# A change to a kernel

A Trainium2 kernel in raw Bass. Each change is traced through the code before it is run; then its result is given, and at the end why.

## The inputs

From the reference program:

~~~python
kernel_name = 'mk_metaformer_d4_conv_nhwc128_r4_5825f9'
~~~

The reference program's inputs, by name, type and shape:

~~~text
x: float32 [32, 16, 16, 32]
L0_conv_w_qkv: float32 [32, 384]
L0_conv_w_out: float32 [128, 32]
L0_conv_b_out: float32 [32]
L0_conv_ln_scale: float32 [32]
L0_ffn_sigma: float32 [16]
L0_ffn_phi: float32 [1024, 16]
L0_ffn_M_u: float32 [4, 3, 32, 32]
L0_ffn_M_phi_plus: float32 [4, 16, 32, 32]
L0_ffn_M_phi_minus: float32 [4, 16, 32, 32]
L0_ffn_log_weights: float32 [4]
L0_ffn_gumbel: float32 [4]
L1_conv_Wa1: float32 [32, 16]
L1_conv_ba1: float32 [16]
L1_conv_Wa2: float32 [32, 16]
L1_conv_ba2: float32 [16]
L1_conv_Wb1: float32 [32, 16]
L1_conv_bb1: float32 [16]
L1_conv_Wb2: float32 [32, 16]
L1_conv_bb2: float32 [16]
L1_conv_ln2_g: float32 [16]
L1_conv_ln2_b: float32 [16]
L1_conv_Wg: float32 [32, 32]
L1_conv_bg: float32 [32]
L1_conv_Wz: float32 [16, 32]
L1_conv_bz: float32 [32]
L1_ffn_W: float32 [32, 32]
L1_ffn_V: float32 [32, 32]
L1_ffn_gamma: float32 [32]
L1_ffn_beta: float32 [32]
L2_conv_W: float32 [9, 32, 32]
L2_ffn_gate_w: float32 [16, 32]
L2_ffn_gate_b: float32 [16]
L2_ffn_weight1: float32 [16, 33, 128]
L2_ffn_weight2: float32 [16, 129, 32]
L3_conv_W: float32 [9, 32, 32]
L3_ffn_W: float32 [32, 32]
L3_ffn_V: float32 [32, 32]
L3_ffn_gamma: float32 [32]
L3_ffn_beta: float32 [32]
~~~

## The kernel

This version passes the check below. Parts that the changes do not touch are left out, as marked.

~~~python
import math
from contextlib import ExitStack
import numpy as np
import concourse.bass as bass
from concourse import mybir
F32 = mybir.dt.float32
I32 = mybir.dt.int32
ALU = mybir.AluOpType
ACT = mybir.ActivationFunctionType
AX = mybir.AxisListType.X
P = 128
B, H, W, C = 32, 16, 16, 32
T = H * W
NQ = P // C
G = B // NQ
NT = T // NQ
CH = 4
BANK = G * T // CH
# ... lines 19 to 37 left out
RES = 8
PASS = T // RES
# ... lines 40 to 45 stand in the diff
FI = 1
TURNS = 3
# ... lines 48 to 54 left out
BUSY_BN = (1, 0, 2)
SETTLED = 2.0 ** -20
# ... lines 57 to 82 left out
def build(nc, force_steps=True, **d):
    x, out = d["x"], d["out"]
    with ExitStack() as ctx:
# ... lines 86 to 89 left out
        xQ = sb("xQ", [P, G, T])
        xR = sb("xR", [P, NT, B])
        xN = xR[:, :, :].rearrange("p (g k) c -> p g k c", g=G)
        xn = sb("xn", [P, G * T])
        xnQ = xn[:, :].rearrange("p (g t) -> p g t", g=G)
        xnH = xR[:, :, :].rearrange("p t b -> p (t b)").rearrange("p (h g w) -> p h g w", h=H, g=G)
        sq = sb("sq", [P, 2, BANK])
# ... lines 97 to 99 left out
        N_W, N_FILT, N_RAW = FREQ * 2 * C, (AR + LAGS) * C, FRACS * C * C
# ... lines 101 to 105 left out
        arena = sb("arena", [P, AT_W2 + N_W])
        bank = ctx.enter_context(nc.psum_tensor("bank", [P, 8, BANK], F32))
# ... lines 108 to 115 left out
        centre = c_["centre"]
        mean32 = c_["mean32"]
        ident, ones, quarter = c_["ident"], c_["ones"], c_["quarter"]
# ... lines 119 to 167 left out
        rwt, rvt, rgam, rbet, band = ([c_[f"{n}{i}"] for i in range(2)]
                                      for n in ("rwt", "rvt", "rgam", "rbet", "band"))
# ... lines 170 to 173 left out
        unsettled = sb("unsettled", [1, 2], I32)
        block = ctx.enter_context(nc.Block())
        s = {}
        def S(name):
            if name not in s:
                s[name] = sem(name)
            return s[name]
        def chunkQ(a, j):
            return a[:, 2 * j:2 * j + 2, :]
# ... lines 183 to 186 left out
        def flat(a, j):
            return a[:, j * BANK:(j + 1) * BANK]
        xQf = xQ[:, :, :].rearrange("p g t -> p (g t)")
        xRf = xR[:, :, :].rearrange("p t b -> p (t b)")
        LN_TRI, LN_RNN = 3, 4
        def grid_cols(a, k):
            return a.rearrange("p (n j) -> p n j", j=W)[:, :, 4 * k:4 * k + 4]
        LN_EPS = [LN_CONV, LN_TOK, LN_TOK, LN_CONV, LN_TOK, LN_CONV, LN_TOK, LN_CONV, LN_TOK]
        def ln_at(k):
            return CH * k - (3 if k > 2 else 0)
        def norm_of(i):
            return i // CH if i < ln_at(2) + 1 else (i + 3) // CH
        def var_bank(i):
            if i == ln_at(7):
                return CH - 1
            return [2, 4, 6, 4, 6, 6, 6, 6, 6][norm_of(i)] + i % 2
# ... lines 203 to 208 left out
        def ln_spread(pe, i):
            pe.wait_ge(S("ln_squared"), i + 1)
            if i >= 2:
                pe.wait_ge(S("ln_logged"), i - 1)
            pe.matmul(bank[:, var_bank(i), :], mean32, sq[:, i % 2, :], start=True, stop=True)\
                .then_inc(S("ln_var"), 1)
# ... lines 215 to 222 left out
        def centre_four(pe, k, j, src, qs, signal=True):
            for q in qs:
                for r in range(NQ):
                    last = pe.matmul(bank[C * r:C * r + C, j, q * P:q * P + P], centre[:, C * q:C * q + C],
                                     src[:, r, QT * j:QT * j + QT, :], start=True, stop=True)
            if signal and qs[-1] == NQ - 1:
                last.then_inc(S("ln_centred"), 1)
        def back_bank(i):
            return [0, 7][i]
# ... lines 232 to 255 left out
        def ln_square(act, i):
            act.wait_ge(S("ln_centred"), i + 1)
            if i >= 2:
                act.wait_ge(S("ln_var"), i - 1)
            act.activation(sq[:, i % 2, :], bank[:, centre_bank(i), :], ACT.Square).then_inc(S("ln_squared"), 1)
# ... lines 261 to 286 left out
        def cut(n):
            at[0] += n
            assert at[0] <= (9216 if at[1] is attn_scratch else 24000)
            return at[1][:, at[0] - n:at[0]]
# ... lines 291 to 324 left out
        upd = a_bd.rearrange("p m g i -> p (m g i)")[:, 2048:4096]
        zst = cut(4 * 64).rearrange("p (k n) -> p k n", k=4)
        at[0] = 0
        y_ = cut(G * RES * (PASS + 1)).rearrange("p (h r n g) -> p h r n g", h=2, r=RES, g=HALF)
# ... lines 329 to 334 stand in the diff
        rst = cut(16)
        at[0] = XM_END
        carry = cut(H * 6 * B).rearrange("p (h w b) -> p h w b", h=H, w=6)
# ... lines 338 to 344 left out
        pool_ = cut((E // 2 + 1) * B).rearrange("p (e b) -> p e b", b=B)
        hid = cut(E * B).rearrange("p (two e b) -> p two e b", two=2, b=B)
        moB = cut(4 * C).rearrange("p (j o) -> p j o", o=C)
        assert at[0] + 1024 <= XM_END - G * T
# ... lines 349 to 355 stand in the diff
                return []
            return [2 * at + part if at < FILT_TWICE else FILT_TWICE + at]
        def back(j, q, r):
# ... lines 359 to 382 stand in the diff
            return pool_[64 * par:64 * par + C, 0:E // 2, q:B:NQ].rearrange("p e g -> p g e")
        def pooled_of(q, par):
            return bank[C * q:C * q + C, 0, :].rearrange("p (g m) -> p g m", g=G)[:, :, E * q + par:E * q + E:2]
        def load_x(engine, half, qs):
            gs = slice(G // 2 * half, G // 2 * half + G // 2)
            for q in qs:
                engine.dma_start(xN[C * q:C * q + C, gs, :, :],
                                 x.rearrange("(g q) (h v) w c -> q (h v w) g c", q=NQ, v=1)
                                 [q].rearrange("(r k) g c -> r g k c", k=8)[:, gs]).then_inc(S(f"x_in{half}"), 16)
# ... lines 392 to 425 left out
        def _(pool):
            n = [0]
            def link(ins):
                n[0] += 1
                ins.then_inc(S("pool_step"), 1)
                pool.wait_ge(S("pool_step"), n[0])
# ... lines 432 to 441 left out
            def spread_turn(m):
                pool.wait_ge(S("filt_sb"), m + 1)
                for w_ in (1, 0):
                    to = slice(0, 2 * C if w_ else P)
# ... lines 446 to 448 left out
            for u in range(U):
# ... lines 450 to 452 left out
                if u == 0:
# ... lines 454 to 456 left out
                    pool.sem_inc(S("phi_cols"), 1)
                n_ = u - SCALE_FROM + 1
                if 1 <= n_ < FRACS:
                    pool.wait_ge(S("wm_scaled"), n_ + 1)
                    link(pool.tensor_tensor(wm_raw[:, n_, :], wm_raw[:, n_, :], wm_raw[:, n_ - 1, :], ALU.add))
                if n_ == FRACS - 1:
                    pool.sem_inc(S("wm_seg"), 1)
            pool.wait_ge(S("stu_ps"), 1)
# ... lines 465 to 487 stand in the diff
                    link(pool.memset(pool_[64 * par + C:64 * par + C + 1, :, :], 1.0))
                    link(pool.memset(pool_[64 * par:64 * par + C, E // 2, :], 0.0))
                def diagonal(j):
                    pool.wait_ge(S("moe_sum"), j + 1)
                    link(pool.tensor_scalar(share_d[:, j, :], ident, mo[:, 8 + j:9 + j], None, ALU.mult))
                    pool.sem_inc(S("share_d"), 1)
                for j in range(4):
# ... lines 495 to 501 stand in the diff
                               sq[:, 0, :].rearrange("p (r n) -> p r n", r=NQ), ALU.add).then_inc(S("x_back"), 1)
        @block.tensor
        def _(pe):
            mm = pe.matmul
            def full(ps, lhsT, rhs):
                return mm(ps, lhsT, rhs, start=True, stop=True)
            def keep_busy(n, k, cols=BANK):
                for _ in range(n):
                    full(bank[:, k, 0:cols], ident, consts[:, 0:cols])
# ... lines 511 to 523 left out
            def filters(m):
# ... lines 525 to 530 left out
                two = [slice(64 * half, 64 * half + 64) for half in range(2)]
# ... lines 532 to 805 left out
            ln_spread(pe, ln_at(LN_RNN) + 3)
            def last_rows(to, by, onto=True):
                for r in range(NQ):
                    for q in range(NQ):
# ... lines 810 to 816 stand in the diff
                pe.wait_ge(S("bn_mean_in"), i + 1)
                full(bank[:, 4, 0:1], quarter, mv[:, 0:1]).then_inc(S("bn_mean"), 1)
# ... lines 819 to 890 stand in the diff
                    ln_spread(pe, ln_at(k))
                centre_at(1, range(2, NQ))
                centre_at(2)
                def rows_back(j, rs_):
# ... lines 895 to 898 left out
                    if rs_[-1] == NQ - 1:
                        last.then_inc(S("back_ps"), 1)
                def centre_next(j):
                    pe.wait_ge(S("x_back"), CH * i + j + 1)
                    ln_centre(pe, ln_at(k + 1) + j, four_rows(x4, j))
                for h in range(1, H):
                    pe.wait_ge(S("row_done"), H * i + h)
# ... lines 906 to 912 left out
                    elif j >= 0 and turn == 3:
                        centre_next(j)
# ... lines 915 to 921 stand in the diff
                    else:
                        ln_spread(pe, ln_at(k) + (h + 1) // 2)
                if i == 1:
                    wx(1, k + 1, 0)
                pe.wait_ge(S("row_done"), H * (i + 1))
                last_rows(3, centre).then_inc(S("ln_centred"), 1)
                ln_spread(pe, ln_at(k + 1) + 2)
# ... lines 929 to 935 stand in the diff
                else:
                    keep_busy(BUSY_LOGITS, 5)
            def experts():
# ... lines 939 to 943 left out
                pe.wait_ge(S("x_back"), CH)
# ... lines 945 to 952 left out
                def turn_shares(j):
# ... lines 954 to 957 left out
                    for h in range(2):
                        to = bank[:, 4 if (j, h) == (3, 1) else 4 + j, T + h * P:T + (h + 1) * P]
# ... lines 960 to 996 left out
                for half in range(2):
                    pe.wait_ge(S("eo_bd"), half + 1)
                    for g in range(4 * half, 4 * half + 4):
                        rows = slice(64 * (g % 2), 64 * (g % 2) + 64)
# ... lines 1001 to 1011 stand in the diff
            def link(ins):
                n[0] += 1
                ins.then_inc(S("act_step"), 1)
                act.wait_ge(S("act_step"), n[0])
            def lnexp():
                act.preload_act_table_set("natural_log_exp_and_others")
# ... lines 1018 to 1043 left out
            def a_k(u):
# ... lines 1045 to 1047 left out
                for g in range(2):
                    last = act.activation(kE[:, u % 2, g * T:(g + 1) * T], bank[:, 0, g * T:(g + 1) * T], ACT.Exp,
                                          bias=nkm[:, 2 * u + g:2 * u + g + 1],
# ... lines 1051 to 1157 left out
            def sigmoids():
                act.preload_act_table_set("sigmoid_and_others")
# ... lines 1160 to 1162 left out
            def blocks_of_a(gs):
                for g in gs:
                    ins = act.activation(a_bd[:, :, g, :], a_s.rearrange("p (m i) -> p m i", i=16), ACT.Copy,
                                         scale=par16[:, g:g + 1])
# ... lines 1167 to 1178 left out
            for k in range(2):
                act.wait_ge(S("z_cols"), k + 1)
                act.activation(flat(z_cols, k), bank[:, 4 + k, :], ACT.Copy).then_inc(S("z_cols_sb"), 1)
                if k == 0:
                    lnexp()
            for k in range(2):
                act.wait_ge(S("z_c"), k + 1)
                act.activation(flat(zq, k), flat(zc, k), ACT.Square).then_inc(S("z_sq"), 1)
            for k in range(2):
                act.wait_ge(S("z_var"), k + 1)
                of_half = slice(32 * k, 32 * k + 32)
                link(act.activation(zst[:, 2, of_half], zst[:, 1, of_half], ACT.Ln, bias=LN_TOK, scale=1.0 / CT))
                act.activation(zst[:, 3, of_half], zst[:, 2, of_half], ACT.Exp, scale=-0.5).then_inc(S("z_rstd"), 1)
            for k in range(2):
# ... lines 1193 to 1255 stand in the diff
                        ln_square(act, ln_at(k) + j)
                    ln_rstd(act, ln_at(k) + j)
# ... lines 1258 to 1263 left out
                    ln_rstd(act, ln_at(k + 1) + j)
                if i == 0:
# ... lines 1266 to 1272 stand in the diff
                act.activation(ex[:, j, :], bank[:, 4 + j, 0:T], ACT.Exp,
                               bias=mo[:, 52 + j:53 + j], accum_out=mo[:, 4 + j:5 + j]).then_inc(S("moe_exp"), 1)
# ... lines 1275 to 1299 left out
            act.wait_ge(S("expert_ps"), HID_PS)
            act.activation(hid[:, :, :, :], bank[:, 2:4, :].rearrange("p two (e k b) -> p two e k b", k=2, b=B)[:, :, :, 0, :], ACT.Gelu)\
# ... lines 1302 to 1308 stand in the diff
            n = [0]
            def link(ins):
                n[0] += 1
                ins.then_inc(S("dve_step"), 1)
                dve.wait_ge(S("dve_step"), n[0])
# ... lines 1314 to 1346 left out
            def v_k(u):
                dve.wait_ge(S("k_ps"), u + 1)
                dve.tensor_reduce(out=nkm[:, 2 * u:2 * u + 2],
                                  in_=bank[:, 0, :].rearrange("p (g t) -> p g t", g=2),
                                  axis=AX, op=ALU.max, negate=True).then_inc(S("k_max"), 1)
            def v_q(u):
                dve.wait_ge(S("q_ps"), u + 1)
                link(dve.tensor_reduce(out=qm[:, u % 2, :], in_=bank[:, 2, :].rearrange("p (k r) -> p k r", r=32),
                                       axis=AX, op=ALU.max, negate=True, apply_transpose=True))
# ... lines 1356 to 1499 left out
            dve.tensor_tensor(bz2[:, :], bank[:, 6, 0:1], bz, ALU.add).then_inc(S("bz2"), 1)
# ... lines 1501 to 1504 left out
            dve.tensor_scalar(wz[:, :, :], wz[:, :, :], g2, None, ALU.mult).then_inc(S("wz_g"), 1)
            for k in range(2):
                dve.wait_ge(S("z_rstd"), k + 1)
                dve.wait_ge(S("z_c"), k + 1)
                dve.tensor_tensor(of_rows(flat(zn, k)), of_rows(flat(zc, k)), spread_rows(zst[:, 3, :], k), ALU.mult)\
                    .then_inc(S("z_n"), 1)
            dve.wait_ge(S("gate"), 1)
# ... lines 1512 to 1521 stand in the diff
                dve.wait_ge(S("ln_rstd"), n + 1)
                dve.tensor_tensor(flat(xn, k), bank[:, k, :], rs[:, n % 2, :], ALU.mult).then_inc(S("ln_applied"), 1)
# ... lines 1524 to 1530 left out
            statistics(0, 0)
# ... lines 1532 to 1538 stand in the diff
                dve.wait_ge(S("bn_mean_in"), i + 1)
                dve.wait_ge(S("bn_mean"), i + 1)
                link(dve.tensor_tensor(rst[:, 1:2], mv[:, 0:1], bank[:, 4, 0:1], ALU.subtract))
                dve.scalar_tensor_tensor(out=rst[:, 2:3], in0=rst[:, 1:2], scalar=rst[:, 1:2], in1=mv[:, 1:2],
                                         op0=ALU.mult, op1=ALU.add).then_inc(S("bn_var_in"), 1)
                link(dve.tensor_copy(rst[:, 0:1], bank[:, 4, 0:1]))
                dve.wait_ge(S("bn_rstd"), i + 1)
# ... lines 1546 to 1597 stand in the diff
                def add_back(j):
# ... lines 1599 to 1605 stand in the diff
                    dve.wait_ge(S("ln_rstd"), n + 1)
                    if i == 0:
                        to = tokens(xmQ, j).rearrange("p g (n r) -> p r n g", r=NQ)
                        of, by = (a.rearrange("p (r n g) -> p r n g", r=NQ, g=G) for a in (bank[:, j, :], rs[:, n % 2, :]))
                    else:
                        to, of, by = flat(xm, j), bank[:, j, :], rs[:, n % 2, :]
                    dve.tensor_tensor(to, of, by, ALU.mult).then_inc(S("ln_applied"), 1)
                for h in range(1, H):
                    dve.wait_ge(S("row_ps"), (H - 1) * i + h)
                    dve.scalar_tensor_tensor(out=carry[:, h, 1:5, :],
                                             in0=bank[:, 4 + h % 2, 0:P].rearrange("p (w b) -> p w b", b=B), scalar=0.0,
                                             in1=xn[:, h * P:(h + 1) * P].rearrange("p (w b) -> p w b", b=B),
                                             op0=ALU.max, op1=ALU.add).then_inc(S("row_done"), 1)
# ... lines 1619 to 1632 left out
            def experts():
# ... lines 1634 to 1678 left out
                for half in range(2):
                    js = slice(2 * half, 2 * half + 2)
                    dve.tensor_tensor(moD[:, js, :, :],
                                      moB[:, js, :].rearrange("p j (m o) -> p j m o", m=1).to_broadcast([P, 2, 4, C]),
                                      moM[:, js, :].rearrange("p j (m o) -> p j m o", o=1).to_broadcast([P, 2, 4, C]),
                                      ALU.mult).then_inc(S("eo_bd"), 1)
                dve.wait_ge(S("moe_ps"), 4)
                dve.wait_ge(S("x_back"), CH)
                for j in range(CH):
                    for half in range(2):
# ... lines 1689 to 1699 stand in the diff
    f = np.float32
# ... lines 1701 to 1777 left out
~~~

## The check

Each version is built for the chip and then run in the instruction-level simulator with its race detector on. The run must end, and the outputs must be finite and agree with the reference within bounds. A version can fail by a data race, a semaphore race, a deadlock, NaN or inf, wrong values, a read of memory that it has not written, or a refusal by the build. The simulator fills memory that was never written with NaN and refuses most reads of bytes that still belong to an earlier tile.

## Change 1, to the kernel above

~~~diff
--- before.py
+++ after.py
@@ -40,6 +40,11 @@
 HALF = G // 2
 STEPS = 17
 LAST_RES = (STEPS - 1) % RES
+RES0 = NQ
+PASS0 = T // RES0
+STEPS0 = 3 * RES0
+CHAINS0 = [(0, H // 2), (H // 2, H)]
+EARLY0 = RES0 + 1
 HT = T // 2
 FREQ = HT
 LAGS = T // 4
@@ -329,6 +334,9 @@
         z_ = cut(G * T).rearrange("p (h r n g) -> p h r n g", h=2, r=RES, g=HALF)
         y_old = cut(PASS * G).rearrange("p (h n g) -> p h n g", h=2, g=HALF)
         moved = cut(2)
+        y4 = arena[:, 0:RES0 * (PASS0 + 1) * G].rearrange("p (r n g) -> p r n g", r=RES0, g=G)
+        z4 = z_.rearrange("p h r n g -> p (h r n g)").rearrange("p (r n g) -> p r n g", r=RES0, g=G)
+        y4_old = cut(PASS0 * G).rearrange("p (n g) -> p n g", g=G)
         yT = cut(2 * G * PASS).rearrange("p (k g c) -> p k g c", k=2, g=G)
         bst = cut(CH * 6).rearrange("p (k n) -> p k n", n=6)
         mv = cut(2)
@@ -349,7 +357,7 @@
         moD = cut(4 * P).rearrange("p (j m o) -> p j m o", j=4, m=4)
         moM = cut(16).rearrange("p (j m) -> p j m", j=4)
         share_d = cut(4 * P).rearrange("p (j n) -> p j n", j=4)
-        ln_src = {0: lambda j: chunkQ(xQ, j), LN_RNN: lambda j: grid_cols(xQf, j)}
+        ln_src = {0: lambda j: chunkQ(xQ, j), LN_RNN: lambda j: flat(xRf, j)}
         def filter_turn(i, part):
             at = i - FILT_FROM
             if not 0 <= at < C // 2 - FILT_TWICE or (at >= FILT_TWICE and part):
@@ -359,24 +367,30 @@
             return xQ[C * q:C * q + C, :, TC * j + r:TC * j + TC:NQ]
         def before(h, r):
             return y_[:, h, RES - 1, 0:PASS, :] if r == 0 else y_[:, h, r - 1, 1:PASS + 1, :]
-        xs, x4 = (a.rearrange("p (r m g) -> p r m g", r=NQ, g=G) for a in (xRf, xQf))
+        x4 = xQf.rearrange("p (r m g) -> p r m g", r=NQ, g=G)
+        def grid4(a, hs):
+            return a.rearrange("p (h k) g -> p h k g", k=NQ)[:, slice(*hs)]
+        def of_residue(a, r):
+            return a.rearrange("p (k r h g) -> p r h k g", k=CH, r=RES0, g=G)[:, r]
+        def blocks0(c):
+            return NQ * CHAINS0[c][0], NQ * CHAINS0[c][1]
+        def place0(c, s):
+            return bank[:, 4 + 2 * c + s % 2, T * (s % RES0 // 2):T * (s % RES0 // 2) + T]
         def four_rows(a, j):
             return a[:, :, QT * j:QT * j + QT, :]
-        def state_sum(r):
-            return (xs[:, r % NQ, r // NQ::2, :].rearrange("p n (h g) -> p h n g", h=2),
-                    xQ[:, :, r:T:RES].rearrange("p (h g) n -> p h n g", h=2),
-                    y_[:, :, r, 1:PASS + 1, :])
+        def state_sum(r, hs=(0, H)):
+            return (grid4(x4[:, r], hs), of_residue(xRf, r)[:, slice(*hs)], grid4(y4[:, r, 1:PASS0 + 1, :], hs))
         def store(engine, q, ks, done):
             engine.dma_start(out.rearrange("(g q) h w c -> q (h w) g c", q=NQ)[q]
                              .rearrange("(r k) g c -> r g k c", k=RES)[:, :, ks],
                              xN[C * q:C * q + C, :, ks, :]).then_inc(S(done), 16)
         FIRST_OUT, LAST_OUT = slice(LAST_RES + 1, RES), slice(0, LAST_RES + 1)
         def store_first(engine, qs):
-            engine.wait_ge(S("x_early"), 2 * RES - LAST_RES - 1)
+            engine.wait_ge(S("x_early"), EARLY0 + RES - LAST_RES - 1)
             for q in qs:
                 store(engine, q, FIRST_OUT, "stored")
         def store_last(engine, qs):
-            engine.wait_ge(S("x_early"), 2 * RES)
+            engine.wait_ge(S("x_early"), EARLY0 + RES)
             for q in qs:
                 store(engine, q, LAST_OUT, "stored")
         def pooled_to(q, par):
@@ -465,23 +479,20 @@
             for par in range(2):
                 link(pool.memset(b_s[:, par::2, W * (1 - par):W * (1 - par) + W], 0.0))
             pool.sem_inc(S("b_zero"), 1)
-            def add_states(i):
-                pool.wait_ge(S("x_early"), RES * (i + 1))
-                pool.wait_ge(S("verdict"), i + 1)
-                by_steps = pool.value_load(unsettled[0:1, i:i + 1], min_val=0, max_val=1)
+            def add_states():
+                pool.wait_ge(S("x_early"), EARLY0)
+                pool.wait_ge(S("verdict"), 1)
+                by_steps = pool.value_load(unsettled[0:1, 0:1], min_val=0, max_val=1)
                 with pool.If(by_steps != 0):
-                    pool.wait_ge(S(f"y_step{i}"), T + 1)
-                    for r in range(RES):
-                        pool.tensor_tensor(*state_sum(r), ALU.add).then_inc(S(f"x_again{i}"), 1)
-                        pool.wait_ge(S(f"x_again{i}"), r + 1)
+                    pool.wait_ge(S("y_step0"), T + 1)
+                    for r in range(RES0):
+                        pool.tensor_tensor(*state_sum(r), ALU.add).then_inc(S("x_again0"), 1)
+                        pool.wait_ge(S("x_again0"), r + 1)
             pool.wait_ge(S("x_tri"), CH)
-            def guess(i):
-                for h in range(2):
-                    link(pool.memset(y_[:, h, RES - 1, 1:PASS + 1, :], 0.5))
-                    link(pool.memset(y_[:, h, RES - 1, 0:1, :], 0.0))
-                pool.sem_inc(S("y_guess"), 1)
-            guess(0)
-            add_states(0)
+            link(pool.memset(y4[:, RES0 - 1, 1:PASS0 + 1, :], 0.5))
+            link(pool.memset(y4[:, RES0 - 1, 0:1, :], 0.0))
+            pool.sem_inc(S("y_guess"), 1)
+            add_states()
             def experts():
                 pool.wait_ge(S("ln_applied"), ln_at(7))
                 for par in range(2):
@@ -495,7 +506,10 @@
                     diagonal(j)
             experts()
             pool.wait_ge(S("x_moe"), 2 * CH)
-            guess(1)
+            for h in range(2):
+                link(pool.memset(y_[:, h, RES - 1, 1:PASS + 1, :], 0.5))
+                link(pool.memset(y_[:, h, RES - 1, 0:1, :], 0.0))
+            pool.sem_inc(S("y_guess"), 1)
             pool.wait_ge(S("x_back"), 2 * CH - 1)
             pool.wait_ge(S("back_sb"), 1)
             pool.tensor_tensor(four_rows(x4, 3).rearrange("p r n g -> p r (n g)"), four_rows(x4, 3).rearrange("p r n g -> p r (n g)"),
@@ -810,7 +824,7 @@
                         last = mm(bank[C * q:C * q + C, to, r * P:(r + 1) * P], by[:, C * r:C * r + C],
                                   carry[:, H - NQ:H, 1:5, G * q:G * q + G], start=not onto, stop=True, skip_group_check=onto)
                 return last
-            def rnn(i, k):
+            def moments(i, k):
                 for j in range(WX_EARLY[i], CH):
                     wx(i, k, j)
                 keep_busy(BUSY_BN[0], 7)
@@ -819,72 +833,95 @@
                 keep_busy(BUSY_BN[1], 7)
                 pe.wait_ge(S("bn_var_in"), i + 1)
                 full(bank[:, 5, 0:1], quarter, rst[:, 2:3]).then_inc(S("bn_var"), 1)
-                if i == 0:
-                    keep_busy(BUSY_BN[2], 7)
-                else:
-                    last_rows(back_bank(1), ident, onto=False).then_inc(S("back_ps"), 1)
-                    keep_busy(BUSY_BN[0], 6)
+            def first_centre(k):
+                centre_four(pe, k, 0, x4, range(NQ), signal=False)
+                centre_four(pe, k, 1, x4, range(0, 2))
+            def rnn0(k):
+                moments(0, k)
+                keep_busy(BUSY_BN[2], 7)
+                pe.wait_ge(S("y_guess"), 1)
+                for s_ in range(STEPS0):
+                    r = s_ % RES0
+                    for c in range(2):
+                        n0, n1 = blocks0(c)
+                        if s_ > 0:
+                            pe.wait_ge(S("step_y0"), 2 * (s_ - 1) + c + 1)
+                        pe.wait_ge(S("seeded"), 2 * s_ + c + 1)
+                        last_y = y4[:, RES0 - 1, n0:n1, :] if r == 0 else y4[:, r - 1, 1 + n0:1 + n1, :]
+                        mm(place0(c, s_), rvt[0], last_y, start=False, stop=True, skip_group_check=True)\
+                            .then_inc(S("step_ps0"), 1)
+                pe.wait_ge(S("x_early"), RES0)
+                centre_four(pe, k + 1, 0, x4, range(NQ))
+                pe.wait_ge(S("settled_rows"), 1)
+                full(bank[0:1, 3, 0:1], moved[:, 1:2], ones[:, 0:1]).then_inc(S("settled_sum"), 1)
+                centre_four(pe, k + 1, 1, x4, range(0, 2))
+                ln_spread(pe, ln_at(k + 1))
+                pe.wait_ge(S("verdict"), 1)
+                by_steps = pe.value_load(unsettled[0:1, 0:1], min_val=0, max_val=1)
+                with pe.If(by_steps != 0):
+                    for r in range(RES0):
+                        last = full(bank[:, 4 + r, :], rwt[0], of_residue(xn[:, :], r))
+                    last.then_inc(S("v_step0"), 1)
+                    with pe.Fori(0, PASS0) as n4:
+                        for r in range(RES0):
+                            pe.wait_ge(S("y_step0"), n4 * RES0 + (r + 1))
+                            mm(bank[:, 2 + r % 2, 0:G], ident, z4[:, r, bass.ds(n4, 1), :], start=True, stop=False)
+                            y_at = y4[:, RES0 - 1, bass.ds(n4, 1), :] if r == 0 else y4[:, r - 1, bass.ds(n4 + 1, 1), :]
+                            mm(bank[:, 2 + r % 2, 0:G], rvt[0], y_at, start=False, stop=True).then_inc(S("v_step0"), 1)
+                    pe.wait_ge(S("x_again0"), RES0)
+                    first_centre(k + 1)
+                    full(bank[0:1, 3, 0:1], moved[:, 1:2], ones[:, 0:1]).then_inc(S("v_step0"), 1)
+                    pe.wait_ge(S("y_step0"), T + 2)
+                    full(bank[:, var_bank(ln_at(k + 1)), :], mean32, sq[:, ln_at(k + 1) % 2, :]).then_inc(S("v_step0"), 1)
+            def rnn1(k):
+                moments(1, k)
+                last_rows(back_bank(1), ident, onto=False).then_inc(S("back_ps"), 1)
+                keep_busy(BUSY_BN[0], 6)
                 def place(s, h):
                     return bank[:, 4 + h + 2 * (s % 2), 0:PASS * HALF]
                 def drive(s, h):
                     mm(place(s, h), ident, z_[:, h, s % RES, :, :], start=True, stop=False)
-                pe.wait_ge(S("bn_rstd"), i + 1)
-                pe.wait_ge(S("y_guess"), i + 1)
-                pe.wait_ge(S("z_in"), RES * i + 1)
-                for h in range(2):
-                    drive(0, h)
+                pe.wait_ge(S("bn_rstd"), 2)
+                pe.wait_ge(S("y_guess"), 2)
                 for s_ in range(STEPS):
                     for h in range(2):
                         if s_ > 0:
-                            pe.wait_ge(S(f"step_y{i}{h}"), s_)
-                        mm(place(s_, h), rvt[i], before(h, s_ % RES), start=False, stop=True)\
-                            .then_inc(S(f"step_ps{i}{h}"), 1)
+                            pe.wait_ge(S(f"step_y1{h}"), s_)
+                        else:
+                            pe.wait_ge(S("z_in"), h + 1)
+                            drive(0, h)
+                        mm(place(s_, h), rvt[1], before(h, s_ % RES), start=False, stop=True).then_inc(S(f"step_ps1{h}"), 1)
                         if s_ + 1 < STEPS:
                             if s_ + 1 < RES:
-                                pe.wait_ge(S("z_in"), RES * i + s_ + 2)
-                            if (i, s_, h) == (1, 0, 1):
+                                pe.wait_ge(S("z_in"), 2 * (s_ + 1) + h + 1)
+                            if (s_, h) == (0, 1):
                                 pe.wait_ge(S("back_sb"), 1)
                             drive(s_ + 1, h)
-                if i == 0:
-                    pe.wait_ge(S("x_early"), RES)
-                    centre_four(pe, k + 1, 0, xs, range(NQ))
-                pe.wait_ge(S("settled_rows"), i + 1)
+                pe.wait_ge(S("settled_rows"), 2)
                 full(bank[0:1, 3, 0:1], moved[:, 1:2], ones[:, 0:1]).then_inc(S("settled_sum"), 1)
-                if i == 0:
-                    centre_four(pe, k + 1, 1, xs, range(0, 2))
-                    ln_spread(pe, ln_at(k + 1))
-                pe.wait_ge(S("verdict"), i + 1)
-                by_steps = pe.value_load(unsettled[0:1, i:i + 1], min_val=0, max_val=1)
+                pe.wait_ge(S("verdict"), 2)
+                by_steps = pe.value_load(unsettled[0:1, 1:2], min_val=0, max_val=1)
                 with pe.If(by_steps != 0):
                     with pe.Fori(0, PASS) as n8:
                         for r in range(RES):
                             mm(bank[:, 6 + r % 2, 0:G], ident, z_[:, :, r, bass.ds(n8, 1), :], start=True, stop=False)
-                            pe.wait_ge(S(f"y_step{i}"), n8 * RES + (r + 1))
+                            pe.wait_ge(S("y_step1"), n8 * RES + (r + 1))
                             y_at = y_[:, :, RES - 1, bass.ds(n8, 1), :] if r == 0 else y_[:, :, r - 1, bass.ds(n8 + 1, 1), :]
-                            mm(bank[:, 6 + r % 2, 0:G], rvt[i], y_at, start=False, stop=True).then_inc(S(f"v_step{i}"), 1)
-                    if i == 1:
-                        pe.wait_ge(S("y_step1"), T + 1)
-                        for r in range(RES):
-                            if r >= 1:
-                                pe.wait_ge(S("rows_again"), r)
-                            for g in range(G):
-                                to = bank[0:PASS, 4 + g // HALF, (g % HALF) * P:(g % HALF + 1) * P]
-                                mm(to, y_[:, g // HALF, r, 1:PASS + 1, g % HALF], ident, start=True, stop=False)
-                                last = mm(to, x4[:, r % NQ, r // NQ::2, g], ident, start=False, stop=True)
-                            last.then_inc(S("sums_again"), 1)
-                    if i == 0:
-                        pe.wait_ge(S("x_again0"), RES)
-                        centre_four(pe, k + 1, 0, xs, range(NQ), signal=False)
-                        centre_four(pe, k + 1, 1, xs, range(0, 2))
-                        full(bank[0:1, 3, 0:1], moved[:, 1:2], ones[:, 0:1]).then_inc(S("v_step0"), 1)
-                        pe.wait_ge(S("y_step0"), T + 2)
-                        full(bank[:, var_bank(ln_at(k + 1)), :], mean32, sq[:, ln_at(k + 1) % 2, :]).then_inc(S("v_step0"), 1)
+                            mm(bank[:, 6 + r % 2, 0:G], rvt[1], y_at, start=False, stop=True).then_inc(S("v_step1"), 1)
+                    pe.wait_ge(S("y_step1"), T + 1)
+                    for r in range(RES):
+                        if r >= 1:
+                            pe.wait_ge(S("rows_again"), r)
+                        for g in range(G):
+                            to = bank[0:PASS, 4 + g // HALF, (g % HALF) * P:(g % HALF + 1) * P]
+                            mm(to, y_[:, g // HALF, r, 1:PASS + 1, g % HALF], ident, start=True, stop=False)
+                            last = mm(to, x4[:, r % NQ, r // NQ::2, g], ident, start=False, stop=True)
+                        last.then_inc(S("sums_again"), 1)
             def scan(i, k):
-                x_in = [xs, x4][i]
                 def centre_at(j, qs=range(NQ)):
                     if i == 1:
                         pe.wait_ge(S("x_moe"), 2 * j + 2)
-                    centre_four(pe, k, j, x_in, qs)
+                    centre_four(pe, k, j, x4, qs)
                 if i == 1:
                     centre_at(0)
                     centre_at(1, range(0, 2))
@@ -915,7 +952,7 @@
                     elif j >= 1:
                         ln_spread(pe, ln_at(k + 1) + j - 1)
                         if j == 2:
-                            mm(bank[:, 3, :], centre, four_rows(x_in, 3), start=True, stop=False, skip_group_check=True)
+                            mm(bank[:, 3, :], centre, four_rows(x4, 3), start=True, stop=False, skip_group_check=True)
                     elif h == 2:
                         pe.wait_ge(S("ln_logged"), ln_at(k) + 1)
                         centre_at(3)
@@ -929,7 +966,7 @@
                 ln_spread(pe, ln_at(k + 1) + 3)
                 if i == 0:
                     pe.wait_ge(S("ln_applied"), ln_at(k + 1) + 1)
-                    mm(bank[:, back_bank(0), :], ident, four_rows(x_in, 3), start=True, stop=False, skip_group_check=True)
+                    mm(bank[:, back_bank(0), :], ident, four_rows(x4, 3), start=True, stop=False, skip_group_check=True)
                     last_rows(back_bank(0), ident).then_inc(S("back_ps"), 1)
                 if i == 1:
                     wx(1, k + 1, 1)
@@ -1001,11 +1038,11 @@
                         last = full(bank[:, 4 + g % 4, half * T:half * T + T], moD[rows, g // 2, :, :], pm[rows, g // 2, :])
                         if g % 4 >= 2:
                             last.then_inc(S("moe_ps"), 1)
-            rnn(0, 4)
+            rnn0(4)
             scan(0, 5)
             experts()
             scan(1, 7)
-            rnn(1, 8)
+            rnn1(8)
         @block.scalar
         def _(act):
             n = [0]
@@ -1193,63 +1230,84 @@
                 act.wait_ge(S("z_tr"), k + 1)
                 act.activation(flat(zT, k), bank[:, 6 + k, :], ACT.Copy).then_inc(S("z_t"), 1)
             ln_act(act, LN_RNN)
-            def rnn(i, k):
+            def deviation(i):
                 act.wait_ge(S("bn_var"), i + 1)
                 link(act.activation(rst[:, 5:6], bank[:, 5, 0:1], ACT.Ln, bias=LN_TOK))
                 act.activation(rst[:, 6:7], rst[:, 5:6], ACT.Exp, scale=-0.5).then_inc(S("bn_rstd"), 1)
                 sigmoids()
-                if i == 1:
-                    act.wait_ge(S("back_ps"), 2 * CH)
-                    act.activation(sq[:, 0, :], bank[:, back_bank(1), :], ACT.Copy).then_inc(S("back_sb"), 1)
+            def rnn0(k):
+                deviation(0)
+                for s_ in range(STEPS0):
+                    if s_ == STEPS0 - 1:
+                        act.wait_ge(S("y_saved"), 1)
+                    for c in range(2):
+                        n0, n1 = blocks0(c)
+                        act.wait_ge(S("step_ps0"), 2 * s_ + c + 1)
+                        act.activation(y4[:, s_ % RES0, 1 + n0:1 + n1, :], place0(c, s_).rearrange("p (n g) -> p n g", g=G),
+                                       ACT.Sigmoid).then_inc(S("step_y0"), 1)
+                lnexp()
+                ln_square(act, ln_at(k + 1))
+                act.wait_ge(S("verdict"), 1)
+                by_steps = act.value_load(unsettled[0:1, 0:1], min_val=0, max_val=1)
+                with act.If(by_steps != 0):
+                    act.wait_ge(S("x_early"), EARLY0)
+                    act.wait_ge(S("v_step0"), 1)
+                    for r in range(RES0):
+                        link(act.activation(z4[:, r].rearrange("p n g -> p (n g)"), bank[:, 4 + r, :], ACT.Identity,
+                                            bias=rst[:, 10:11], scale=rst[:, 7:8]))
+                    sigmoids()
+                    act.sem_inc(S("y_step0"), 1)
+                    with act.Fori(0, PASS0) as n4:
+                        for r in range(RES0):
+                            act.wait_ge(S("v_step0"), n4 * RES0 + (r + 2))
+                            act.activation(y4[:, r, bass.ds(n4 + 1, 1), :],
+                                           bank[:, 2 + r % 2, 0:G].rearrange("p (n g) -> p n g", n=1),
+                                           ACT.Sigmoid).then_inc(S("y_step0"), 1)
+                    act.wait_ge(S("y_step0"), T + 1)
+                    lnexp()
+                    act.wait_ge(S("v_step0"), T + 2)
+                    act.activation(sq[:, ln_at(k + 1) % 2, :], bank[:, 0, :], ACT.Square).then_inc(S("y_step0"), 1)
+                    act.wait_ge(S("v_step0"), T + 3)
+            def rnn1(k):
+                deviation(1)
+                act.wait_ge(S("back_ps"), 2 * CH)
+                act.activation(sq[:, 0, :], bank[:, back_bank(1), :], ACT.Copy).then_inc(S("back_sb"), 1)
                 for s_ in range(STEPS):
                     if s_ == STEPS - 1:
-                        act.wait_ge(S("y_saved"), i + 1)
+                        act.wait_ge(S("y_kept"), 1)
                     for h in range(2):
-                        act.wait_ge(S(f"step_ps{i}{h}"), s_ + 1)
+                        act.wait_ge(S(f"step_ps1{h}"), s_ + 1)
                         act.activation(y_[:, h, s_ % RES, 1:PASS + 1, :],
                                        bank[:, 4 + h + 2 * (s_ % 2), 0:PASS * HALF].rearrange("p (n g) -> p n g", g=HALF),
-                                       ACT.Sigmoid).then_inc(S(f"step_y{i}{h}"), 1)
-                if i == 1:
-                    store_first(act, (2, 3))
-                else:
-                    lnexp()
-                    ln_square(act, ln_at(k + 1))
-                act.wait_ge(S("verdict"), i + 1)
-                by_steps = act.value_load(unsettled[0:1, i:i + 1], min_val=0, max_val=1)
+                                       ACT.Sigmoid).then_inc(S(f"step_y1{h}"), 1)
+                store_first(act, (2, 3))
+                act.wait_ge(S("verdict"), 2)
+                by_steps = act.value_load(unsettled[0:1, 1:2], min_val=0, max_val=1)
                 with act.If(by_steps != 0):
-                    act.wait_ge(S("x_early"), RES * (i + 1))
-                    if i == 0:
-                        sigmoids()
-                    act.sem_inc(S(f"y_step{i}"), 1)
+                    act.wait_ge(S("x_early"), EARLY0 + RES)
+                    act.sem_inc(S("y_step1"), 1)
                     with act.Fori(0, PASS) as n8:
                         for r in range(RES):
-                            act.wait_ge(S(f"v_step{i}"), n8 * RES + (r + 1))
+                            act.wait_ge(S("v_step1"), n8 * RES + (r + 1))
                             act.activation(y_[:, :, r, bass.ds(n8 + 1, 1), :],
                                            bank[:, 6 + r % 2, 0:G].rearrange("p (h n g) -> p h n g", h=2, n=1),
-                                           ACT.Sigmoid).then_inc(S(f"y_step{i}"), 1)
-                    act.wait_ge(S(f"y_step{i}"), T + 1)
-                    if i == 0:
-                        lnexp()
-                        act.wait_ge(S("v_step0"), T + 1)
-                        act.activation(sq[:, ln_at(k + 1) % 2, :], bank[:, 0, :], ACT.Square).then_inc(S("y_step0"), 1)
-                        act.wait_ge(S("v_step0"), T + 2)
-                    else:
-                        act.wait_ge(S("stored"), 16 * NQ)
-                        for r in range(RES):
-                            act.wait_ge(S("sums_again"), r + 1)
-                            for h in range(2):
-                                for q in range(NQ):
-                                    last = act.activation(
-                                        xN[C * q:C * q + C, HALF * h:HALF * h + HALF, r, :],
-                                        bank[0:PASS, 4 + h, :].rearrange("p (g m) -> p g m", g=HALF)[:, :, C * q:C * q + C],
-                                        ACT.Copy)
-                            last.then_inc(S("rows_again"), 1)
-                        act.wait_ge(S("rows_again"), RES)
-                        for q in range(NQ):
-                            store(act, q, FIRST_OUT, "stored_again")
-                        act.wait_ge(S("stored_again"), 16 * NQ)
-                if i == 1:
-                    act.sem_inc(S("y_final"), 1)
+                                           ACT.Sigmoid).then_inc(S("y_step1"), 1)
+                    act.wait_ge(S("y_step1"), T + 1)
+                    act.wait_ge(S("stored"), 16 * NQ)
+                    for r in range(RES):
+                        act.wait_ge(S("sums_again"), r + 1)
+                        for h in range(2):
+                            for q in range(NQ):
+                                last = act.activation(
+                                    xN[C * q:C * q + C, HALF * h:HALF * h + HALF, r, :],
+                                    bank[0:PASS, 4 + h, :].rearrange("p (g m) -> p g m", g=HALF)[:, :, C * q:C * q + C],
+                                    ACT.Copy)
+                        last.then_inc(S("rows_again"), 1)
+                    act.wait_ge(S("rows_again"), RES)
+                    for q in range(NQ):
+                        store(act, q, FIRST_OUT, "stored_again")
+                    act.wait_ge(S("stored_again"), 16 * NQ)
+                act.sem_inc(S("y_final"), 1)
             def scan(i, k):
                 for j in range(CH):
                     if i or j:
@@ -1266,7 +1324,7 @@
                     act.wait_ge(S("back_ps"), CH)
                     act.activation(four_rows(x4, 3), bank[:, back_bank(0), :].rearrange("p (r n g) -> p r n g", r=NQ, g=G), ACT.Copy)\
                         .then_inc(S("x_back"), 1)
-            rnn(0, 4)
+            rnn0(4)
             scan(0, 5)
             def expert_exp(j):
                 act.wait_ge(S("moe_max"), j + 1)
@@ -1302,7 +1360,7 @@
                 .then_inc(S("hid"), 1)
             lnexp()
             scan(1, 7)
-            rnn(1, 8)
+            rnn1(8)
             store_last(act, (2, 3))
         @block.vector
         def _(dve):
@@ -1512,10 +1570,11 @@
             dve.wait_ge(S("bz2"), 1)
             def add_triangle(k):
                 dve.wait_ge(S("tri_ps"), k + 1)
-                xc = grid_cols(xQf, k)
+                xc = grid_cols(xQf, k).rearrange("p (g h) j -> p j h g", g=G)
                 link(dve.scalar_tensor_tensor(out=flat(upd, k), in0=bank[:, k, :], scalar=bz2[:, :], in1=flat(gate, k),
                                               op0=ALU.add, op1=ALU.mult))
-                dve.tensor_tensor(xc, xc, flat(upd, k).rearrange("p (j n) -> p n j", j=4), ALU.add)\
+                dve.tensor_tensor(flat(xRf, k).rearrange("p (j h g) -> p j h g", j=4, g=G), xc,
+                                  flat(upd, k).rearrange("p (j g h) -> p j h g", j=4, g=G), ALU.add)\
                     .then_inc(S("x_tri"), 1)
             def normalise_cols(k):
                 n = ln_at(LN_RNN) + k
@@ -1532,7 +1591,7 @@
             normalise_cols(2)
             statistics(0, 1)
             normalise_cols(3)
-            def rnn(i, k):
+            def moments(i):
                 for j in range(2, CH):
                     statistics(i, j)
                 dve.bn_aggr(out=mv[:, :], in_=bst[:, :, :]).then_inc(S("bn_mean_in"), 1)
@@ -1546,52 +1605,82 @@
                 link(dve.tensor_tensor(rst[:, 7:8], rst[:, 6:7], rgam[i], ALU.mult))
                 link(dve.scalar_tensor_tensor(out=rst[:, 9:10], in0=rst[:, 7:8], scalar=rst[:, 0:1], in1=rbet[i],
                                               op0=ALU.mult, op1=ALU.subtract))
+            def rnn0(k):
+                moments(0)
+                def seed(c, s_):
+                    hs = slice(*CHAINS0[c])
+                    dve.tensor_scalar(place0(c, s_).rearrange("p (h k g) -> p h k g", k=CH, g=G),
+                                      bank[:, 0:CH, :].rearrange("p k (r h g) -> p r h k g", r=RES0, g=G)[:, s_ % RES0, hs],
+                                      rst[:, 7:8], rst[:, 9:10], ALU.mult, ALU.subtract).then_inc(S("seeded"), 1)
+                seed(0, 0)
+                seed(1, 0)
+                seed(0, 1)
+                dve.wait_ge(S("step_ps0"), 1)
+                seed(1, 1)
+                dve.tensor_scalar(rst[:, 10:11], rst[:, 9:10], -1.0, None, ALU.mult)
+                for s_ in range(STEPS0 - 1):
+                    for c in range(2):
+                        dve.wait_ge(S("step_y0"), 2 * s_ + c + 1)
+                        if s_ + 2 < STEPS0:
+                            seed(c, s_ + 2)
+                    if s_ == 2 * RES0 - 1:
+                        dve.tensor_copy(y4_old[:, :, :], y4[:, s_ % RES0, 1:PASS0 + 1, :]).then_inc(S("y_saved"), 1)
+                    elif s_ >= 2 * RES0:
+                        dve.tensor_tensor(*state_sum(s_ % RES0), ALU.add).then_inc(S("x_early"), 1)
+                def change(n0, n1):
+                    dve.tensor_tensor(y4_old[:, n0:n1, :], y4[:, RES0 - 1, 1 + n0:1 + n1, :], y4_old[:, n0:n1, :], ALU.subtract)\
+                        .then_inc(S("y_saved"), 1)
+                done = 2 * (STEPS0 - 1)
+                dve.wait_ge(S("y_saved"), 1)
+                dve.wait_ge(S("step_y0"), done + 1)
+                dve.tensor_tensor(*state_sum(RES0 - 1, CHAINS0[0]), ALU.add).then_inc(S("x_early"), 1)
+                change(*blocks0(0))
+                dve.wait_ge(S("step_y0"), done + 2)
+                change(*blocks0(1))
+                dve.wait_ge(S("y_saved"), 3)
+                link(dve.tensor_reduce(out=moved[:, 0:1], in_=y4_old.rearrange("p n g -> p (n g)"), axis=AX, op=ALU.max,
+                                       apply_absolute_value=True))
+                dve.tensor_scalar(moved[:, 1:2], moved[:, 0:1], -1.0 if force_steps else SETTLED, None,
+                                  ALU.is_le).then_inc(S("settled_rows"), 1)
+                dve.tensor_tensor(*state_sum(RES0 - 1, CHAINS0[1]), ALU.add).then_inc(S("x_early"), 1)
+                dve.wait_ge(S("settled_sum"), 1)
+                dve.tensor_scalar(unsettled[0:1, 0:1], bank[0:1, 3, 0:1], P - 0.5, None, ALU.is_lt)\
+                    .then_inc(S("verdict"), 1)
+            def rnn1(k):
+                moments(1)
                 for r in range(RES):
                     for h in range(2):
-                        if i == 0:
-                            wx_r = bank[:, r // 4:CH:2, :].rearrange("p k (g n w) -> p n k g w", g=G, w=4)[:, :, :, HALF * h:HALF * h + HALF, r % 4]
-                            z_r = z_[:, h, r, :, :].rearrange("p (n k) g -> p n k g", k=2)
-                        else:
-                            wx_r = bank[:, 0:CH, :].rearrange("p k (a n two g) -> p k a n two g", a=NQ, two=2, g=G)[:, :, r % NQ, :, r // NQ, HALF * h:HALF * h + HALF]
-                            z_r = z_[:, h, r, :, :].rearrange("p (k n) g -> p k n g", k=CH)
-                        last = dve.tensor_scalar(z_r, wx_r, rst[:, 7:8], rst[:, 9:10], ALU.mult, ALU.subtract)
-                    last.then_inc(S("z_in"), 1)
-                if i == 1:
-                    dve.wait_ge(S("x_back"), 2 * CH)
-                    for g in range(G):
-                        for two in range(2):
-                            last = dve.transpose(xN[:, g, NQ * two:NQ * two + NQ, :], x4[:, :, two::2, g])
-                        link(last)
+                        wx_r = bank[:, 0:CH, :].rearrange("p k (a n two g) -> p k a n two g", a=NQ, two=2, g=G)[:, :, r % NQ, :, r // NQ, HALF * h:HALF * h + HALF]
+                        z_r = z_[:, h, r, :, :].rearrange("p (k n) g -> p k n g", k=CH)
+                        dve.tensor_scalar(z_r, wx_r, rst[:, 7:8], rst[:, 9:10], ALU.mult, ALU.subtract).then_inc(S("z_in"), 1)
+                dve.wait_ge(S("x_back"), 2 * CH)
+                for g in range(G):
+                    for two in range(2):
+                        last = dve.transpose(xN[:, g, NQ * two:NQ * two + NQ, :], x4[:, :, two::2, g])
+                    link(last)
                 def add_rows(r):
                     for h in range(2):
                         last = dve.transpose(yT[:, r % 2, HALF * h:HALF * h + HALF, :],
                                              y_[:, h, r, 1:PASS + 1, :].rearrange("p n g -> p g n"))
                     link(last)
                     dve.tensor_tensor(xN[:, :, r, :], xN[:, :, r, :], yT[:, r % 2, :, :], ALU.add).then_inc(S("x_early"), 1)
-                def add_state(r):
-                    if i == 0:
-                        dve.tensor_tensor(*state_sum(r), ALU.add).then_inc(S("x_early"), 1)
-                    else:
-                        add_rows(r)
                 for s_ in range(STEPS - RES - 1, STEPS):
                     for h in range(2):
-                        dve.wait_ge(S(f"step_y{i}{h}"), s_ + 1)
+                        dve.wait_ge(S(f"step_y1{h}"), s_ + 1)
                     if s_ == STEPS - RES - 1:
-                        dve.tensor_copy(y_old[:, :, :, :], y_[:, :, s_ % RES, 1:PASS + 1, :]).then_inc(S("y_saved"), 1)
-                        dve.wait_ge(S("y_saved"), i + 1)
-                    elif s_ < STEPS - 1 or i == 0:
-                        add_state(s_ % RES)
+                        dve.tensor_copy(y_old[:, :, :, :], y_[:, :, s_ % RES, 1:PASS + 1, :]).then_inc(S("y_kept"), 1)
+                        dve.wait_ge(S("y_kept"), 1)
+                    elif s_ < STEPS - 1:
+                        add_rows(s_ % RES)
                 last = (STEPS - 1) % RES
                 link(dve.tensor_tensor(y_old[:, :, :, :], y_[:, :, last, 1:PASS + 1, :], y_old[:, :, :, :], ALU.subtract))
                 link(dve.tensor_reduce(out=moved[:, 0:1], in_=y_old.rearrange("p h n g -> p (h n g)"), axis=AX, op=ALU.max,
                                        apply_absolute_value=True))
                 dve.tensor_scalar(moved[:, 1:2], moved[:, 0:1], -1.0 if force_steps else SETTLED, None,
                                   ALU.is_le).then_inc(S("settled_rows"), 1)
-                dve.wait_ge(S("settled_sum"), i + 1)
-                dve.tensor_scalar(unsettled[0:1, i:i + 1], bank[0:1, 3, 0:1], P - 0.5, None, ALU.is_lt)\
-                    .then_inc(S("verdict"), 1)
-                if i == 1:
-                    add_state(last)
+                dve.wait_ge(S("settled_sum"), 2)
+                dve.tensor_scalar(unsettled[0:1, 1:2], bank[0:1, 3, 0:1], P - 0.5, None, ALU.is_lt).then_inc(S("verdict"), 1)
+                add_rows(last)
             def scan(i, k):
                 ln_apply_rows(dve, k, 0, carry[:, 0, 1:5, :])
                 dve.wait_ge(S("ln_applied"), ln_at(k) + 1)
@@ -1599,7 +1688,7 @@
                     dve.wait_ge(S("back_ps"), CH * i + j + 1)
                     dve.tensor_tensor(four_rows(x4, j).rearrange("p r n g -> p r (n g)"),
                                       bank[:, j, :].rearrange("p (r n) -> p r n", r=NQ),
-                                      four_rows([xs, x4][i], j).rearrange("p r n g -> p r (n g)"), ALU.add)\
+                                      four_rows(x4, j).rearrange("p r n g -> p r (n g)"), ALU.add)\
                         .then_inc(S("x_back"), 1)
                 def normalise(j):
                     n = ln_at(k + 1) + j
@@ -1689,11 +1778,11 @@
                         x_ = four_rows(x4, j)[:, :, :, 4 * half:4 * half + 4]
                         new = bank[:, 4:8, half * T + TC * j:half * T + TC * j + TC].rearrange("p b (n r) -> p r n b", r=NQ)
                         dve.tensor_tensor(x_, x_, new, ALU.add).then_inc(S("x_moe"), 1)
-            rnn(0, 4)
+            rnn0(4)
             scan(0, 5)
             experts()
             scan(1, 7)
-            rnn(1, 8)
+            rnn1(8)
 def lay_out(x, **w):
     import numpy as np
     w = {k: np.asarray(v) for k, v in w.items()}
~~~

### Trace

1. The hunks in order.
 - Constants: RES0=4, PASS0=64, STEPS0=12, CHAINS0=(0,8),(8,16), EARLY0=5.
 - Arena: `y4` (arena 0:2080), `z4` over `z_`, new `y4_old` of 512 floats; later cuts shift.
 - `ln_src[LN_RNN]` becomes a flat chunk of xR.
 - Helpers: `xs` goes; `of_residue`, `place0` (banks 4-7), `state_sum`; store thresholds on `x_early`.
 - Pool: guess into `y4`, fallback adds on `x_again0`.
 - PE: `moments`, `rnn0` (`seeded`, `step_y0`, `step_ps0`), `rnn1` (`z_in` per half).
 - PE scan: x4 for both layers.
 - ACT: `rnn0`/`rnn1`, new link calls inside an If, `y_kept`.
 - DVE: triangle result into xR; seeds, sums, verdict; in-place `add_back`.

2. Arena. `y_` needs 8·8·33=2112 columns and `y4` 4·65·8=2080, so `y4` ends before `z_`. The memset of `y4[:, RES0 - 1]` covers 1560:2080, not the bytes of the old guess. Could triangle buffers still live there? Pool first executes `pool.wait_ge(S("x_tri"), CH)`, and printed x_tri increments follow tri_ps, gate and bz2. PE reads of triangle operands precede tri_ps. XM_END and line 338 onward are left out; growth is 2 KiB per partition.

3. Layout. Token t=16h+w, w=4k+j. The triangle writes chunk k as (j h g); `upd` is (j g h), read as j h g, and xc's n is (g h). Hence xR is (k j h g), and t mod 4 = j. `of_residue` gives h,k,g at r=j, and t//4=4h+k equals x4's m. The sums address matching tokens. The xR chunk is the LN source, so xn and wx banks keep (r h g), as `seed` reads them. Each operand has three free dimensions.

4. xR is now written earlier than before, and `xnH`/`xN` alias it. PE reads of the old contents lie before tri_ps in program order, and `add_triangle` waits `tri_ps`. Any other reader is in lines left out. x4 overwrites xQ only from s_=8, after DVE's own triangle reads of xQ.

5. Seeds. seed(0,0) goes to bank 4, (1,0) to 6, (0,1) to 5, and (1,1) to 7 after `step_ps0`≥1, behind the bank-7 keep_busy. Step s=0 waits seeded≥1 or 2. Middle, s=5,c=1: PE waits step_y0≥10 and seeded≥12. DVE emits seed(c,s+2) after step_y0≥2s+c+1, so ACT has left that bank. Last, s=11,c=1: seeded≥24, step_ps0=24. No two engines meet in one bank, and each semaphore has one producer.

6. Is the seed added? `full(bank[:, 4, 0:1], ...)` and the bank-5 twin use start=True on one column. The Trainium skill's PSUM page says that this clears the bits of the whole bank over the written quadrants, that VectorE writes do not set them, and that a clear bit means overwrite. So for chain 0, s=0..3 (each half of banks 4 and 5, except column 0) the seed is lost. Those matmuls set the bits, so s=4..11 add correctly. The first pass is only a guess, so this costs convergence; the fallback, if taken, recomputes every state from zero. It is not by itself a wrong answer.

7. First reads. s=0 reads y4[3,0:64], memset to 0.5 and 0. Chain 1 at s=4 reads y4[3,32], written by chain 0 at s=3; its wait step_y0≥8 covers count 7. At s=11 ACT waits `y_saved`≥1, from DVE's copy after s_=7, so no cycle.

8. Sums. x_early rises at s_=8,9,10 to 3, at `state_sum(3, CHAINS0[0])` to 4, and finally to 5. PE at x_early≥4 centres j=0 and the first part of j=1, blocks 0:32, which chain 0 covers. The remaining blocks are read after `verdict`, a later DVE instruction than the last sum. Banks 0-3 are free, because all seeds precede these sums.

9. Verdict and fallback when taken. PE writes banks 4-7 from xn: v_step0=1. ACT fills z4 with scale rst[7] and bias rst[10]=-rst[9], then y_step0=1. First trip: PE waits 1, v_step0=2, ACT waits 2, y_step0=2. n4=32,r=0: PE waits 129, ACT waits 130. Last n4=63,r=3: PE waits 256, v_step0=257, y_step0=257=T+1. Pool adds four residues, PE waits x_again0=4, recentres, v_step0=258; ACT squares, y_step0=258; PE's variance gives 259, which ACT awaits. var_bank(17)=7, destroyed by the r=3 drive, is rewritten here. xR is intact, so Pool's sums do not add twice.

10. The fallback not taken. `link(act.activation(z4[:, r]...` increments Python's n four times at build, but act_step moves only if the branch runs. `deviation(1)` then calls link and would wait for a count four too high: a hang. The old If bodies printed contain no link. Whether the branch runs depends on `-1.0 if force_steps else SETTLED`. With the printed default `force_steps=True`, `is_le -1.0` on an absolute maximum is 0, the sum is 0 < 127.5, and unsettled is 1: always taken. With False, step 6's poor first pass leaves chain 0 only four seeded steps before the compared state, which also pushes toward taken, but the data are not given. The caller is left out.

11. rnn1. z_in reaches 2r+h+1; PE waits h+1, then 2(s+1)+h+1, up to 16. drive(1,1) on bank 7 still follows back_sb. x_early goes 5 to 12 after seven add_rows, matching EARLY0+RES-LAST_RES-1=12, and 13 at the end, matching store_last. y_kept has one increment.

12. Scan 0 in place. add_back(j) waits back_ps, behind PE's reads of chunk j. Chunk 3 is read for bank 3 and back_bank(0) before ACT overwrites it after back_ps. Left-out scan lines cannot be checked for `xs`.

13. Weighing. Lost seeds affect only the guess. The one serious fault is the conditional link, a hang only if layer 0 is judged settled; the printed default forbids that. On the default build the riskiest new access, the early centring of x4 at x_early≥4, is closed by `state_sum(RES0 - 1, CHAINS0[0])`. The forecast is a pass, with a hang as the main alternative.

Verdict before the run: it passes the check (chance of passing: 62 in 100).

### Result

The version passed the check.

## Why change 1 passed

A near version failed with a data race:

~~~text
PsumBankConflict: PSUM bank conflict (core 0): PE WRITE(bank) and the earlier DVE WRITE(bank) both use PSUM bank 4, partitions 0-31, and nothing orders them: the earlier instruction is DVE instruction #258 and engine PE is only synchronized with DVE instructions through #256.
[cut]
~~~

From that version to this one (the hunks that bear on the fault; 2 others are left out):

~~~diff
--- before.py
+++ after.py
@@ -44,5 +44,5 @@
 PASS0 = T // RES0
 STEPS0 = 3 * RES0
-CHAINS0 = [(0, 6), (6, 11), (11, H)]
+CHAINS0 = [(0, H // 2), (H // 2, H)]
 EARLY0 = RES0 + 1
 HT = T // 2
@@ -375,4 +375,6 @@
         def blocks0(c):
             return NQ * CHAINS0[c][0], NQ * CHAINS0[c][1]
+        def place0(c, s):
+            return bank[:, 4 + 2 * c + s % 2, T * (s % RES0 // 2):T * (s % RES0 // 2) + T]
         def four_rows(a, j):
             return a[:, :, QT * j:QT * j + QT, :]
@@ -841,12 +843,11 @@
                 for s_ in range(STEPS0):
                     r = s_ % RES0
-                    for c in range(3):
+                    for c in range(2):
                         n0, n1 = blocks0(c)
                         if s_ > 0:
-                            pe.wait_ge(S("step_y0"), 3 * (s_ - 1) + c + 1)
-                        if s_ == 0 or c == 0:
-                            pe.wait_ge(S("seeded"), s_ + 3 if s_ else c + 1)
+                            pe.wait_ge(S("step_y0"), 2 * (s_ - 1) + c + 1)
+                        pe.wait_ge(S("seeded"), 2 * s_ + c + 1)
                         last_y = y4[:, RES0 - 1, n0:n1, :] if r == 0 else y4[:, r - 1, 1 + n0:1 + n1, :]
-                        mm(bank[:, 4 + r, G * n0:G * n1], rvt[0], last_y, start=False, stop=True, skip_group_check=True)\
+                        mm(place0(c, s_), rvt[0], last_y, start=False, stop=True, skip_group_check=True)\
                             .then_inc(S("step_ps0"), 1)
                 pe.wait_ge(S("x_early"), RES0)
@@ -1241,9 +1241,8 @@
                     if s_ == STEPS0 - 1:
                         act.wait_ge(S("y_saved"), 1)
-                    for c in range(3):
+                    for c in range(2):
                         n0, n1 = blocks0(c)
-                        act.wait_ge(S("step_ps0"), 3 * s_ + c + 1)
-                        act.activation(y4[:, s_ % RES0, 1 + n0:1 + n1, :],
-                                       bank[:, 4 + s_ % RES0, G * n0:G * n1].rearrange("p (n g) -> p n g", g=G),
+                        act.wait_ge(S("step_ps0"), 2 * s_ + c + 1)
+                        act.activation(y4[:, s_ % RES0, 1 + n0:1 + n1, :], place0(c, s_).rearrange("p (n g) -> p n g", g=G),
                                        ACT.Sigmoid).then_inc(S("step_y0"), 1)
                 lnexp()
@@ -1609,35 +1608,34 @@
             def rnn0(k):
                 moments(0)
-                def seed(r, hs=(0, H)):
-                    dve.tensor_scalar(bank[:, 4 + r, :].rearrange("p (h k g) -> p h k g", k=CH, g=G)[:, slice(*hs)],
-                                      bank[:, 0:CH, :].rearrange("p k (r h g) -> p r h k g", r=RES0, g=G)[:, r, slice(*hs)],
+                def seed(c, s_):
+                    hs = slice(*CHAINS0[c])
+                    dve.tensor_scalar(place0(c, s_).rearrange("p (h k g) -> p h k g", k=CH, g=G),
+                                      bank[:, 0:CH, :].rearrange("p k (r h g) -> p r h k g", r=RES0, g=G)[:, s_ % RES0, hs],
                                       rst[:, 7:8], rst[:, 9:10], ALU.mult, ALU.subtract).then_inc(S("seeded"), 1)
-                for hs in CHAINS0:
-                    seed(0, hs)
-                seed(1)
-                seed(2)
+                seed(0, 0)
+                seed(1, 0)
+                seed(0, 1)
                 dve.wait_ge(S("step_ps0"), 1)
-                seed(3)
+                seed(1, 1)
                 dve.tensor_scalar(rst[:, 10:11], rst[:, 9:10], -1.0, None, ALU.mult)
                 for s_ in range(STEPS0 - 1):
-                    r = s_ % RES0
-                    dve.wait_ge(S("step_y0"), 3 * s_ + 3)
-                    if s_ < 2 * RES0:
-                        seed(r)
-                    else:
-                        dve.tensor_tensor(*state_sum(r), ALU.add).then_inc(S("x_early"), 1)
+                    for c in range(2):
+                        dve.wait_ge(S("step_y0"), 2 * s_ + c + 1)
+                        if s_ + 2 < STEPS0:
+                            seed(c, s_ + 2)
                     if s_ == 2 * RES0 - 1:
-                        dve.tensor_copy(y4_old[:, :, :], y4[:, r, 1:PASS0 + 1, :]).then_inc(S("y_saved"), 1)
+                        dve.tensor_copy(y4_old[:, :, :], y4[:, s_ % RES0, 1:PASS0 + 1, :]).then_inc(S("y_saved"), 1)
+                    elif s_ >= 2 * RES0:
+                        dve.tensor_tensor(*state_sum(s_ % RES0), ALU.add).then_inc(S("x_early"), 1)
                 def change(n0, n1):
                     dve.tensor_tensor(y4_old[:, n0:n1, :], y4[:, RES0 - 1, 1 + n0:1 + n1, :], y4_old[:, n0:n1, :], ALU.subtract)\
                         .then_inc(S("y_saved"), 1)
-                done = 3 * (STEPS0 - 1)
+                done = 2 * (STEPS0 - 1)
                 dve.wait_ge(S("y_saved"), 1)
                 dve.wait_ge(S("step_y0"), done + 1)
                 dve.tensor_tensor(*state_sum(RES0 - 1, CHAINS0[0]), ALU.add).then_inc(S("x_early"), 1)
+                change(*blocks0(0))
                 dve.wait_ge(S("step_y0"), done + 2)
-                change(0, blocks0(1)[1])
-                dve.wait_ge(S("step_y0"), done + 3)
-                change(blocks0(1)[1], PASS0)
+                change(*blocks0(1))
                 dve.wait_ge(S("y_saved"), 3)
                 link(dve.tensor_reduce(out=moved[:, 0:1], in_=y4_old.rearrange("p n g -> p (n g)"), axis=AX, op=ALU.max,
~~~

The easiest place to break was the overlap of DVE seeding with PE stepping in PSUM. The rule comes from the Trainium skill's PSUM page, and the message applies it: two engines may not be in one bank and quadrant at once, and disjoint columns do not help.

In the near version all three chains of residue 0 were seeded into bank 4 (`bank[:, 4 + r, :]` sliced by chain). PE's first step waited only `s_ + 3 if s_ else c + 1`, that is `seeded` ≥ 1, so it could write bank 4 while DVE still wrote the other chains' columns. The message fits: PE is synchronized through #256, the earlier DVE write is #258. Likely these are the first and third seed.

`place0` removes the sharing: chain 0 uses banks 4 and 5, chain 1 uses 6 and 7, and the step parity picks the bank. While PE is on bank 4 at `seeded` ≥ 1, DVE goes on to 6 and 5. `seed(1, 1)` into bank 7 waits `step_ps0` ≥ 1, behind the `keep_busy` matmuls there. Afterwards `seed(c, s_ + 2)` re-enters a bank only after `step_y0` ≥ 2s+c+1, when ACT has read it, and PE returns at `seeded` ≥ 2(s+2)+c+1.

On a chip. No chip run of this version is shown, and a pass in the simulator leaves that open.

The trace in hindsight. The forecast was right. Step 5 decided it: its bank map and counts (10 and 12 at s=5, 24 at the end) recount correctly. One reason in step 8 is loose: the seeds for s=11 are issued at s_=9, after the s_=8 sum, so not all seeds precede all the sums; its conclusion holds because every seed precedes the fourth `x_early`, which PE awaits. Step 2 on XM_END, step 4 on other xR readers, step 10 on the caller and step 12 on the scan rested on left-out lines; step 8's "blocks 0:32" also needs QT, which is not printed. The pass settles those doubts for the build that ran. Step 10's hang, four `link` calls inside `act.If`, remains in the passing version when the branch is not taken; that case is not shown to have run. Step 6's lost seeds also remain and concern the guess passes.

To carry over. When one engine seeds PSUM for several chains while PE already steps the first, check that each chain's wait covers every write to that bank and quadrant, not only to its own columns, or that the chains sit in separate banks.
